# Order of the level-one parents' epilogue inside `run`, around the switch from the first group's pools to the second-level pools

A Trainium2 kernel in Tile, reviewed for correctness before it was run.

## The reference

~~~python
import numpy as np
import jax
import jax.numpy as jnp
def _softmax(x, axis=-1):
    return jax.nn.softmax(x, axis=axis)
def _gelu(x):
    return jax.nn.gelu(x, approximate=True)
def _silu(x):
    return jax.nn.silu(x)
def _sigmoid(x):
    return jax.nn.sigmoid(x)
def _layernorm(x, axis=-1, eps=1e-05):
    m = jnp.mean(x, axis=axis, keepdims=True)
    v = jnp.var(x, axis=axis, keepdims=True)
    return (x - m) / jnp.sqrt(v + eps)
def _scatter_add(tgt, idx, src, axis=0):
    return tgt.at[idx].add(src)
def _segment_sum(src, seg, n):
    return jax.ops.segment_sum(src, seg, n)
kernel_name = 'mk_adaln_ffn_d1_seqx_r4_e95f4a'
def setup_inputs(seed: int=0):
    np.random.seed(seed)
    _w = jnp.asarray
    def _rec_inputs():
        import jax
        import jax.numpy as jnp
        _rk = jax.random.key(seed)
        x = -7.109e-05 + 0.9999 * jax.random.normal(jax.random.fold_in(_rk, 1), (64, 64, 1024), jnp.float32)
        _lenS = 64 - jax.random.randint(jax.random.fold_in(_rk, 7), (64,), 0, max(1, 64 // 4) + 1, jnp.int32)
        _lenS2 = 64 - jax.random.randint(jax.random.fold_in(_rk, 8), (64,), 0, max(1, 64 // 4) + 1, jnp.int32)
        itok_B_0_15 = jax.random.randint(jax.random.fold_in(_rk, 11), (64,), 0, 16, jnp.int32)
        return (x, itok_B_0_15)
    x, itok_B_0_15 = _rec_inputs()
    def _L0_cond_setup():
        import jax, jax.numpy as jnp
        import numpy as np
        B, C, T = (64, 64, 1024)
        S, D = (16, 64)
        key = jax.random.key(seed)
        k1, k2, k3 = jax.random.split(key, 3)
        x = jax.random.normal(k1, (B, C, T), dtype=jnp.float32)
        condition = jax.random.randint(k2, (B,), 0, S, dtype=jnp.int64)
        bound = float(np.sqrt(6.0 / C))
        weights = jax.random.uniform(k3, (S, C, D), dtype=jnp.float32, minval=-bound, maxval=bound)
        return {'x': x, 'condition': condition, 'weights': weights}
    _L0_cond_all = _L0_cond_setup()
    _L0_cond_in = {k: v for k, v in _L0_cond_all.items() if k in ('weights',)}
    del _L0_cond_all
    def _L0_ffn_setup():
        import jax, jax.numpy as jnp
        import numpy as np
        BATCH, SEQ, D = (2, 512, 1024)
        K, TOPK, RANK = (64, 16, 16)
        ALPHA = 32.0
        SCALING = ALPHA / RANK
        key = jax.random.key(seed)
        k1, k2, k3, k4 = jax.random.split(key, 4)
        x = jax.random.normal(k1, (BATCH, SEQ, D), dtype=jnp.float32)
        A = jax.random.normal(k2, (K, RANK, D), dtype=jnp.float32) * 0.02
        B = jax.random.normal(k3, (K, D, RANK), dtype=jnp.float32) * 0.02
        Wr = jax.random.normal(k4, (K, D), dtype=jnp.float32) * 0.02
        return {'x': x, 'A': A, 'B': B, 'Wr': Wr}
    _L0_ffn_all = _L0_ffn_setup()
    _L0_ffn_in = {k: v for k, v in _L0_ffn_all.items() if k in ('A', 'B', 'Wr')}
    del _L0_ffn_all
    return {'x': x, 'itok_B_0_15': itok_B_0_15, 'L0_cond_weights': _L0_cond_in['weights'], 'L0_ffn_A': _L0_ffn_in['A'], 'L0_ffn_B': _L0_ffn_in['B'], 'L0_ffn_Wr': _L0_ffn_in['Wr']}
def reference(x, itok_B_0_15, L0_cond_weights, L0_ffn_A, L0_ffn_B, L0_ffn_Wr):
    import jax
    import jax.numpy as jnp
    def _L0_cond_ref(x, condition, weights):
        import jax, jax.numpy as jnp
        import numpy as np
        B, C, T = (64, 64, 1024)
        S, D = (16, 64)
        W = weights[condition]
        return jnp.einsum('bct,bcd->bdt', x, W)
    def _L0_ffn_ref(x, A, B, Wr):
        import jax, jax.numpy as jnp
        import numpy as np
        BATCH, SEQ, D = (2, 512, 1024)
        K, TOPK, RANK = (64, 16, 16)
        ALPHA = 32.0
        SCALING = ALPHA / RANK
        prefix = x.shape[:-1]
        xf = x.reshape(-1, x.shape[-1])
        N = xf.shape[0]
        scores = xf @ Wr.T
        top_vals, top_idx = jax.lax.top_k(scores, TOPK)
        gates = jax.nn.softmax(top_vals, axis=-1)
        G = jnp.zeros((N, K), xf.dtype).at[jnp.arange(N)[:, None], top_idx].set(gates)
        h = jnp.einsum('nd,krd->nkr', xf, A)
        out = jnp.einsum('nkr,kdr->nd', h * G[:, :, None], B)
        return (out * SCALING).reshape(*prefix, -1)
    x = x + _L0_ffn_ref(_L0_cond_ref(x, itok_B_0_15, L0_cond_weights), L0_ffn_A, L0_ffn_B, L0_ffn_Wr)
    return x
_drawn_inputs = setup_inputs
def setup_inputs(seed=0):
    import zlib
    import numpy as np
    out = dict(_drawn_inputs(seed))
    spreads = {}
    factors = {}
    for name, (base, spread) in spreads.items():
        noise = np.random.default_rng([zlib.crc32(name.encode()), seed]).standard_normal(out[name].shape)
        drawn = base * np.exp(spread * noise) if base else spread * noise
        out[name] = jnp.asarray(drawn.astype(out[name].dtype))
    for name, factor in factors.items():
        out[name] = (out[name] * factor).astype(out[name].dtype)
    return out
~~~

## The kernel before

This version deadlocked:

~~~text
DeadlockException: Deadlock detected!
Tile w_st_3_1613 (needed by I-1616, InstDMACopy from kernel.py::119) is waiting for a slot of tag 'w_st' of pool 'small' (bufs=2); all of that tag's slots are held by w_st_1_267, w_st_2_1106.
If the tiles on a line above must be live at the same time, raise bufs= for their tag or give some of them another tag.
  line 810, in kernel: with tile.TileContext(nc) as tc:
~~~

~~~python
from contextlib import ExitStack
import concourse.bass as bass
import concourse.tile as tile
from concourse import mybir
from concourse.bass import ds, ts
from concourse.masks import make_identity
from concourse._compat import with_exitstack
F32 = mybir.dt.float32
I32 = mybir.dt.int32
AF = mybir.ActivationFunctionType
ALU = mybir.AluOpType
PSUM = bass.MemoryType.PSUM
P = 128
BANK = 512
TOPK = 16
SCALING = 2.0
TAKEN = -3.0e38
TPG = 4
CH = 4
HN = TPG * P // 2
HALF = BANK // 2
RING = 11
KC = 16
@with_exitstack
def kernel_body(
    ctx: ExitStack,
    tc: tile.TileContext,
    x: bass.AP,
    x_t: bass.AP,
    cond: bass.AP,
    cw: bass.AP,
    a_t: bass.AP,
    b_t: bass.AP,
    wr_t: bass.AP,
    out: bass.AP,
):
    nc = tc.nc
    N, T = x.shape
    B = cond.shape[1]
    C, D = N // B, cw.shape[1]
    KR = b_t.shape[0] * b_t.shape[3] * b_t.shape[2]
    K = wr_t.shape[1]
    NT = N // P
    NG = NT // TPG
    HT = T // 2
    assert 2 * C == P and C == D and KR == T and HT == BANK == CH * P and TOPK == 16
    assert 2 * K == P and NT % TPG == 0
    const = ctx.enter_context(tc.tile_pool(name="const", bufs=1))
    blocks = ctx.enter_context(tc.tile_pool(name="blocks", bufs=1))
    extra = ctx.enter_context(tc.tile_pool(name="extra", bufs=3))
    xp = ctx.enter_context(tc.tile_pool(name="xp", bufs=1))
    small = ctx.enter_context(tc.tile_pool(name="small", bufs=2))
    acc = ctx.enter_context(tc.tile_pool(name="acc", bufs=8, space=PSUM))
    ctx.enter_context(tc.manual_schedule())
    apool = ctx.enter_context(tc.tile_pool(name="apool", bufs=1, side="right"))
    first_group = ctx.enter_context(ExitStack())
    bpool = first_group.enter_context(tc.tile_pool(name="bpool", bufs=1, side="right"))
    mp0 = first_group.enter_context(tc.tile_pool(name="mp0", bufs=5, side="right"))
    rp0 = first_group.enter_context(tc.tile_pool(name="rp0", bufs=3, side="right"))
    bsum = first_group.enter_context(tc.tile_pool(name="bsum", bufs=4, side="right"))
    def add(o, a, b):
        nc.vector.tensor_tensor(o, a, b, ALU.add)
    def sub(o, a, b):
        nc.vector.tensor_tensor(o, a, b, ALU.subtract)
    xq = {}
    def load_x(g: int, i: int, j: int, queue=nc.sync):
        t = xq[g, i, j] = xp.tile([P, CH, HN], F32, tag=f"x{i}{j}", name=f"x_{g}_{i}{j}")
        queue.dma_start(t, x_t[g, i, j])
    def load_block(name, src, r, c, pool, parts=1):
        t = pool.tile(src.shape[2:], F32, name=name)
        for k in range(parts):
            s = ts(k, CH // parts)
            nc.sync.dma_start(t[:, s, :], src[r, c][:, s, :])
        return t
    cond_b = const.tile([P, B], I32)
    load_x(0, 0, 0, nc.scalar)
    a11 = load_block("a11", a_t, 0, 0, apool, 2)
    nc.scalar.dma_start(cond_b, cond.to_broadcast([P, B]))
    load_x(0, 1, 0)
    a21 = load_block("a21", a_t, 1, 0, apool)
    load_x(0, 0, 1)
    load_x(0, 1, 1)
    a12 = load_block("a12", a_t, 0, 1, apool)
    wr_sb = bpool.tile([P, 2 * CH, K], F32, name="wr_sb")
    nc.sync.dma_start(wr_sb, wr_t.rearrange("(c p) k -> p c k", p=P))
    a22 = load_block("a22", a_t, 1, 1, apool)
    b12 = load_block("b12", b_t, 0, 1, bpool)
    b22 = load_block("b22", b_t, 1, 1, bpool)
    b11 = load_block("b11", b_t, 0, 0, bpool)
    b21 = load_block("b21", b_t, 1, 0, bpool)
    row_i = const.tile([P, 1], I32)
    nc.gpsimd.iota(row_i, [[0, 1]], base=0, channel_multiplier=1)
    row = const.tile([P, 1], F32)
    nc.vector.tensor_copy(row[:C], row_i[:C])
    nc.vector.tensor_scalar(row[C:], row_i[C:], float(C), None, ALU.subtract)
    idx = const.tile([P, NT], I32)
    for j in range(2):
        h = slice(j * C, (j + 1) * C)
        nc.vector.tensor_scalar(
            idx[h],
            cond_b[h].rearrange("p (n j) -> p n j", j=2)[:, :, j],
            float(C),
            row[h],
            ALU.mult,
            ALU.add,
        )
    ident = const.tile([P, P], F32)
    make_identity(nc, ident)
    idle = acc.tile([P, P], F32, tag="acc", name="idle")
    for _ in range(10):
        nc.tensor.matmul(idle, lhsT=ident, rhs=ident, start=True, stop=True)
    two_i = bpool.tile([P, K], F32, name="two_i")
    nc.vector.tensor_tensor(two_i, ident[:, 0:K], ident[:, K:P], ALU.add)
    ws = {}
    def gather(g: int):
        w_st = small.tile([P, TPG, D], F32, tag="w_st", name=f"w_st_{g}")
        for i in range(TPG):
            n = g * TPG + i
            nc.gpsimd.indirect_dma_start(
                out=w_st[:, i, :],
                out_offset=None,
                in_=cw,
                in_offset=bass.IndirectOffsetOnAxis(ap=idx[:, n : n + 1], axis=0),
            )
        ws[g] = w_st
    gather(0)
    hb = {
        (i, j): blocks.tile([P, CH, HN], F32, name=f"hb{i}{j}") for i in range(2) for j in range(2)
    }
    gg = blocks.tile([P, TPG * P], F32, name="gg")
    def scores_t(st):
        g = st["g"]
        s = acc.tile([P, 2, HN], F32, tag="acc", name=f"st_{g}")
        for h in range(2):
            for c in range(2 * CH):
                e = slice((c % 2) * K, (c % 2 + 1) * K)
                nc.tensor.matmul(
                    s[e, h, :],
                    lhsT=wr_sb[:, c, :],
                    rhs=xq[g, c // CH, h][:, c % CH, :],
                    start=(h == 0 and c < 2),
                    stop=(c >= 2 * CH - 2),
                    skip_group_check=True,
                )
        st_sb = bpool.tile([P, 2 * HN], F32, tag="st_sb", name=f"st_sb_{g}")
        nc.scalar.copy(st_sb, s.rearrange("p h n -> p (h n)"))
        st["st"] = st_sb
    def turn(st):
        g = st["g"]
        sp = acc.tile([P, TPG, K], F32, tag="acc", name=f"sp_{g}")
        for i in range(TPG):
            nc.tensor.matmul(
                sp[:, i, :], lhsT=st["st"][:, ts(i, P)], rhs=two_i, start=True, stop=True
            )
        zr = bpool.tile([P, TPG, K], F32, tag="zr", name=f"zr_{g}")
        nc.scalar.copy(zr, sp)
        st["zr"] = zr
    def scores(st):
        g = st["g"]
        sw = acc.tile([P, TPG, K], F32, tag="acc", name=f"sw_{g}")
        for i in range(TPG):
            for j in range(2):
                r = slice(j * C, (j + 1) * C)
                if "zr" in st:
                    nc.tensor.matmul(
                        sw[r, i, :],
                        lhsT=ws[g][r, i, :],
                        rhs=st["zr"][r, i, :],
                        start=True,
                        stop=True,
                    )
                    continue
                for k in range(2):
                    nc.tensor.matmul(
                        sw[r, i, ts(k, K // 2)].rearrange("p (d k) -> p d k", d=2),
                        lhsT=ws[g][r, i, :],
                        rhs=halves(st["z"][i // 2, k])[r, i % 2, :, HALF:],
                        start=True,
                        stop=True,
                    )
        scs = small.tile([P, TPG, K], F32, tag="sc", name=f"sc_{g}", bufs=1)
        nc.scalar.copy(scs, sw)
        st["sc"] = scs
    def route_top(st):
        g, scs = st["g"], st["sc"]
        top = small.tile([P, TPG, 16], F32, tag="tops", name=f"tops_{g}", bufs=1)
        neg = small.tile([P, TPG], F32, tag="negs", name=f"negs_{g}", bufs=1)
        e = small.tile([P, TPG, K], F32, tag="es", name=f"es_{g}", bufs=1)
        total = small.tile([P, TPG], F32, tag="totals", name=f"totals_{g}", bufs=1)
        inv = small.tile([P, TPG], F32, tag="invs", name=f"invs_{g}", bufs=1)
        for i in range(TPG):
            nc.vector.max(top[:, i, 0:8], scs[:, i, :])
        nc.vector.tensor_scalar(neg, top[:, :, 0], -1.0, None, ALU.mult)
        st.update(top=top, neg=neg, e=e, total=total, inv=inv)
    def exps(st, *tiles):
        for i in tiles:
            nc.scalar.activation(
                st["e"][:, i, :],
                st["sc"][:, i, :],
                AF.Exp,
                bias=st["neg"][:, i : i + 1],
                scale=1.0,
            )
    def rest(st, *tiles):
        g, top, e, total, inv = (st[k] for k in ("g", "top", "e", "total", "inv"))
        for i in tiles:
            left = small.tile([P, K], F32, tag="left", name=f"left_{g}_{i}", bufs=1)
            left2 = small.tile([P, K], F32, tag="left2", name=f"left2_{g}_{i}", bufs=1)
            nc.vector.match_replace(
                out=left,
                in_to_replace=top[:, i, 0:8],
                in_values=st["sc"][:, i, :],
                imm_value=TAKEN,
            )
            nc.vector.max(top[:, i, 8:16], left)
            nc.vector.match_replace(
                out=left2, in_to_replace=top[:, i, 8:16], in_values=left, imm_value=TAKEN
            )
            nc.vector.scalar_tensor_tensor(
                e[:, i, :],
                left2,
                TAKEN,
                e[:, i, :],
                ALU.is_le,
                ALU.mult,
                accum_out=total[:, i : i + 1],
            )
            if i + 1 == TPG:
                nc.vector.reciprocal(inv, total)
                nc.vector.tensor_scalar(inv, inv, SCALING, None, ALU.mult)
    def scaled(st):
        st["g2"] = []
        for i in range(TPG):
            g2 = small.tile([P, 2, K], F32, tag=f"g2_{i}", name=f"g2_{st['g']}_{i}", bufs=1)
            nc.scalar.activation(
                g2,
                st["e"][:, i, :].unsqueeze(1).to_broadcast([P, 2, K]),
                AF.Copy,
                scale=st["inv"][:, i : i + 1],
            )
            st["g2"].append(g2)
    def gates(st):
        gp = acc.tile([P, TPG, P], F32, tag="acc", name=f"gp_{st['g']}")
        for i in range(TPG):
            nc.tensor.transpose(gp[:, i, :], st["g2"][i].rearrange("p a k -> p (a k)"), ident)
        nc.scalar.copy(gg.rearrange("p (i n) -> p i n", n=P), gp)
    def halves(m):
        return m.rearrange("p s (d k) -> p s d k", d=2)
    def gated(st, i, j):
        g, z = st["g"], st["z"].pop((i, j))
        zp = [acc.tile([P, CH, 2, D], F32, tag="acc", name=f"zp_{g}_{i}{j}_{b}") for b in range(2)]
        for c in range(CH):
            for s in range(2):
                for b in range(2):
                    r = slice(b * C, (b + 1) * C)
                    for e in range(2):
                        nc.tensor.matmul(
                            zp[b][e * D : (e + 1) * D, c, s, :],
                            lhsT=halves(z)[r, s, c // 2, ds(c % 2 * P + e * D, D)],
                            rhs=ws[g][r, 2 * i + s, :],
                            start=True,
                            stop=True,
                        )
        def tokens(t):
            return t.rearrange("p c (s b d) -> p c s b d", s=2, b=2)
        g_ij = tokens(gg[:, ts(i, HN)].unsqueeze(1).to_broadcast([P, CH, HN]))
        for b in range(2):
            nc.vector.tensor_tensor(
                tokens(hb[j, i])[:, :, :, b, :], zp[b], g_ij[:, :, :, b, :], ALU.mult
            )
    def left_sums(l):
        l11, l12, l21, l22 = l[0, 0], l[1, 0], l[0, 1], l[1, 1]
        ops = {"p1": l11, "p2": l12, "p4": l22}
        def tile_of(p):
            ops[p] = extra.tile([P, CH, HN], F32, tag="ex", name=f"sum_{p}")
            return ops[p]
        def s3():
            sub(l21, l11, l21)
            ops["p7"] = l21
        def s2():
            sub(tile_of("p6"), l22, ops["p7"])
        def s1():
            add(tile_of("p5"), ops["p6"], l11)
        def s4():
            sub(tile_of("p3"), l12, ops["p6"])
        def s1_s2():
            add(tile_of("p5"), l21, l22)
            sub(tile_of("p6"), ops["p5"], l11)
        return ops, {"s1": s1, "s2": s2, "s3": s3, "s4": s4, "s1_s2": s1_s2}
    LEAVES = ("p1", "p2", "p3", "p6", "p4", "p7", "p5")
    STAY = ("p1", "p2", "p3", "p5")
    RAW = ("p1", "p2", "p3")
    ORDER = {
        "h": ("p1", "p2", "p4", "p6", "p7", "p5", "p3"),
        "o": ("p1", "p7", "p4", "p6", "p5", "p2", "p3"),
    }
    FIRST = {
        "h": ("p1", "p2", "p5", "p6", "p7", "p4", "p3"),
        "o": ("p1", "p7", "p6", "p2", "p5", "p4", "p3"),
    }
    WIDTH = {"h": HALF + KC, "o": HALF}
    def quads(t, w):
        return [[t[:, 2 * i : 2 * i + 2, ts(j, w)] for j in range(2)] for i in range(2)]
    leaf_d = {}
    for k in "ho":
        for j in ORDER[k]:
            for p in LEAVES:
                if k == "o" or p not in STAY:
                    leaf_d[k, j, p] = tc.dram_tile([P, 2, WIDTH[k]], F32, name=f"{k}_{j}_{p}")
    for j, (r, c) in {"p1": (0, 0), "p2": (1, 0), "p3": (1, 1)}.items():
        (q11, _), (q21, q22) = quads(b_t[r, c], HALF)
        leaf_d.update({("o", j, "p1"): q11, ("o", j, "p2"): q21, ("o", j, "p3"): q22})
    def leaf_steps(k, j, block, pool):
        (q11, q12), (q21, q22) = quads(block, WIDTH[k])
        made = {}
        def staged(name):
            t = pool.tile([P, 2 * (HALF + KC)], F32, tag="leaf", name=name)
            return t[:, : 2 * WIDTH[k]].rearrange("p (c k) -> p c k", c=2)
        def raw():
            for t, p in ((q11, "p1"), (q21, "p2"), (q22, "p3")):
                nc.sync.dma_start(leaf_d[k, j, p], t)
        def step(op_, p, a, b):
            def f():
                made[p] = staged(f"{k}s_{j}_{p}")
                op_(made[p], *(made[v] if isinstance(v, str) else v for v in (a, b)))
                nc.sync.dma_start(leaf_d[k, j, p], made[p])
            return f
        if k == "o":
            steps = [
                step(sub, "p5", q12, q11),
                step(sub, "p6", q22, "p5"),
                step(sub, "p4", q21, "p6"),
                step(sub, "p7", q22, q12),
            ]
            return steps if j in RAW else [raw] + steps
        stay.update({(k, j, "p1"): q11, (k, j, "p2"): q21, (k, j, "p3"): q22, (k, j, "p5"): q12})
        return [
            step(sub, "p7", q22, q12),
            lambda: sub(q12, q12, q11),
            step(sub, "p6", q22, q12),
            step(sub, "p4", q21, "p6"),
        ]
    parents, to_fetch, ring, stay = [], [], [], {}
    def order_of_use():
        for n in range(len(parents) + 1):
            for p in LEAVES:
                m = n - 1 if p in ("p3", "p4") else n
                if 0 <= m < len(parents):
                    par = parents[m]
                    if par["level"] == 2 and (par["kind"] == "o" or p not in STAY):
                        to_fetch.append((par["kind"], par["j"], p))
    def fetch():
        if to_fetch:
            key = to_fetch.pop(0)
            t = pools["bp"].tile([P, 2 * (HALF + KC)], F32, tag="b", name="l{}_{}_{}".format(*key))
            t = t[:, : 2 * WIDTH[key[0]]].rearrange("p (c k) -> p c k", c=2)
            nc.sync.dma_start(t, leaf_d[key])
            ring.append((key, t))
    def weights(k, j, p):
        if (k, j, p) in stay:
            return stay[k, j, p]
        key, t = ring.pop(0)
        assert key == (k, j, p)
        return t
    pools = {"mp": mp0, "rp": rp0}
    def parent(kind, st, j, level, left, whole, done):
        g = st["g"]
        par = {"kind": kind, "g": g, "j": j, "level": level, "done": done}
        width = WIDTH[kind] if g > 1 else HALF
        def begin():
            name = f"m_{g}_{kind}_{j}"
            if g and kind == "h":
                m = pools["zp"].tile([P, 2, 2 * (HALF + KC)], F32, tag="z", name=name)
            else:
                m = pools["mp"].tile([P, 2, BANK], F32, tag="m", name=name)
            v = halves(m)[:, :, :, :width]
            par.update(m=m, v=v, q=[[v[:, i, k, :] for k in range(2)] for i in range(2)])
            par.update(bank={}, val={}, width=width)
        def whole_w(c):
            w = whole[j][:, c, :]
            return w.rearrange("p (d k) -> p d k", d=2)[:, :, :HALF] if kind == "h" else w
        def half(s):
            par["bank"][s] = acc.tile([P, BANK], F32, tag="acc", name=f"{kind}_{g}_{j}_{s}")
            for c in range(CH):
                piece(s, c)
            copy_out(s)
        def copy_out(s):
            b = par["bank"][s].rearrange("p (d k) -> p d k", d=2)
            nc.scalar.copy(par["v"][:, s, :, :], b)
        def piece(s, c):
            nc.tensor.matmul(
                par["bank"][s],
                lhsT=left()[j][:, c, ts(s, P)],
                rhs=whole_w(c),
                start=c == 0,
                stop=c == CH - 1,
                skip_group_check=True,
            )
        def both():
            for s in range(2):
                par["bank"][s] = acc.tile([P, BANK], F32, tag="acc", name=f"{kind}_{g}_{j}_{s}")
            for c in range(CH):
                for s in range(2):
                    piece(s, c)
            for s in range(2):
                copy_out(s)
        def prepare():
            lp = pools["lp"]
            t1, t2, t3, t4 = (
                lp.tile([P, 2, P], F32, tag=n, name=f"l_{n}")
                for n in ("t1", "t2", "t3", "t4")
            )
            (l11, l21), (l12, l22) = quads(left()[j], P)
            add(t1, l21, l22)
            sub(t2, t1, l11)
            sub(t3, l11, l21)
            sub(t4, l12, t2)
            par["leaf"] = dict(p1=l11, p2=l12, p3=t4, p4=l22, p5=t1, p6=t2, p7=t3)
        def mm(bank, p, first):
            w, v = weights(kind, j, p), par["leaf"][p]
            for c in range(2):
                nc.tensor.matmul(
                    bank,
                    lhsT=v[:, c, :],
                    rhs=w[:, c, :width],
                    start=first and c == 0,
                    stop=c == 1,
                    skip_group_check=True,
                )
            if (kind, j, p) not in stay:
                fetch()
        par.update(begin=begin, half=half, both=both, prepare=prepare, mm=mm)
        return par
    def run(par, before, after, hooks):
        two = par and par["level"] == 2
        tail = before and before["level"] == 2
        def bank(n):
            par["bank"][n] = acc.tile(
                [P, par["width"]],
                F32,
                tag="acc",
                name=f"{par['kind']}_{par['g']}_{par['j']}_{n}",
            )
            return par["bank"][n]
        def copied(n):
            lt = pools["lt"].tile(
                [P, HALF + KC], F32, tag=n, name=f"l_{n}", bufs=2 if n == "a" else 1
            )
            par["val"][n] = lt[:, : par["width"]]
            nc.scalar.copy(par["val"][n], par["bank"]["x"])
        def part(pr, i, j, n, v):
            add(pr["q"][i][j], pr["bank"][n], pr["val"][v])
        def third():
            before["mm"](before["bank"]["x"], "p3", False)
            nc.scalar.copy(before["q"][0][1], before["bank"]["x"])
        def fourth():
            before["mm"](before["bank"]["w"], "p4", False)
            part(before, 1, 0, "w", "a")
        if par:
            par["begin"]()
        if two:
            par["mm"](bank("x"), "p1", True)
            copied("r1")
            par["mm"](bank("y"), "p2", True)
            part(par, 0, 0, "y", "r1")
        elif par and hooks["both"]:
            par["both"]()
        elif par:
            par["half"](0)
        if tail:
            third()
        if two:
            par["mm"](par["bank"]["x"], "p6", False)
            copied("a")
        if tail:
            fourth()
        for f in hooks["mid"]:
            f()
        if after and after["level"] == 2:
            after["prepare"]()
        for f in hooks["late"]:
            f()
        if two:
            par["mm"](bank("w"), "p7", True)
            par["mm"](par["bank"]["x"], "p5", False)
            copied("b")
            part(par, 1, 1, "w", "b")
        elif par and not hooks["both"]:
            par["half"](1)
        if before:
            before["done"](before["m"], before["v"])
        for f in hooks["end"]:
            f()
    def finish(par, st):
        o, q = st["os"][0, 1], par["q"]
        for s, k, v in ((0, 0, q[0][0]), (1, 1, q[1][1]), (0, 1, par["val"]["b"]), (1, 0, par["val"]["a"])):
            add(o[:, s, ts(k, HALF)], o[:, s, ts(k, HALF)], v)
        z = acc.tile([P, HALF], F32, tag="acc", name="last_z")
        for s, k, p, b, queue in ((0, 1, "p3", z, nc.sync), (1, 0, "p4", par["bank"]["w"], nc.scalar)):
            par["mm"](b, p, p == "p3")
            add(o[:, s, ts(k, HALF)], b, o[:, s, ts(k, HALF)])
            queue.dma_start(out[ts(st["g"] * TPG + s, P), ts(1, BANK)], o[:, s, :])
    def z_parents(st, order, levels, whole):
        st["z"] = {}
        held, m_, v_ = set(), {}, {}
        def acc_to(a, b):
            add(v_[a], v_[a], v_[b])
        def done(j):
            def f(m, v):
                m_[j], v_[j] = m, v
                held.add(j)
                if j == "p2":
                    acc_to("p2", "p1")
                    st["z"][0, 0] = m
                elif j == "p6":
                    acc_to("p1", "p6")
                elif j == "p3":
                    acc_to("p1", "p3")
                    st["z"][0, 1] = m_["p1"]
                if j == "p7":
                    assert "p6" in held
                    acc_to("p7", "p1")
                if {"p7", "p4"} <= held and (1, 0) not in held:
                    held.add((1, 0))
                    acc_to("p4", "p7")
                    st["z"][1, 0] = m_["p4"]
                if {"p7", "p4", "p5"} <= held and (1, 1) not in held:
                    held.add((1, 1))
                    acc_to("p7", "p5")
                    st["z"][1, 1] = m_["p7"]
                    acc_to("p1", "p5")
            return f
        return [
            parent("h", st, j, n, lambda: st["x_ops"], whole, done(j))
            for j, n in zip(order, levels)
        ]
    def load_res(st, *quarters):
        g = st["g"]
        st.setdefault("os", {})
        for i, j in quarters:
            o = st["os"][i, j] = pools["rp"].tile([P, 2, BANK], F32, tag="o", name=f"o_{g}_{i}{j}")
            nc.sync.dma_start(
                o,
                x[ds((g * TPG + 2 * i) * P, 2 * P), ts(j, BANK)].rearrange("(s p) t -> p s t", p=P),
            )
    def o_parents(st, order, levels, whole):
        g = st["g"]
        m_ = {}
        def into(i, j, t, last=False):
            o = st["os"][i, j]
            add(o, o, t)
            if last:
                nc.sync.dma_start(
                    out[ds((g * TPG + 2 * i) * P, 2 * P), ts(j, BANK)].rearrange(
                        "(s p) t -> p s t", p=P
                    ),
                    o,
                )
        def late():
            if {"p2", "p5", "p4"} <= m_.keys():
                into(0, 1, m_["p5"])
        def done(j):
            def f(m, v):
                m_[j] = m
                if j == "p1":
                    into(0, 0, m)
                elif j == "p2":
                    into(0, 0, m, True)
                    late()
                elif j == "p6":
                    add(m_["p1"], m_["p1"], m)
                    into(1, 0, m_["p1"], {"p7", "p4"} <= m_.keys())
                elif j == "p4":
                    into(1, 0, m, {"p7", "p6"} <= m_.keys())
                    late()
                elif j == "p7":
                    into(1, 1, m)
                    into(1, 0, m, {"p4", "p6"} <= m_.keys())
                elif j == "p5":
                    assert {"p6", "p7"} <= m_.keys()
                    add(m, m, m_["p1"])
                    into(1, 1, m, True)
                    late()
                else:
                    into(0, 1, m, True)
            return f
        return [
            parent("o", st, j, n, lambda: st["h_ops"], whole, done(j))
            for j, n in zip(order, levels)
        ]
    at2 = apool.tile([P, CH, 2 * (HALF + KC)], F32, name="at2")
    at3 = apool.tile([P, CH, 2 * (HALF + KC)], F32, name="at3")
    at4 = apool.tile([P, CH, 2 * (HALF + KC)], F32, name="at4")
    ar = {"p1": a11, "p2": a21, "p3": a22, "p4": at4, "p5": a12, "p6": at2, "p7": at3}
    bt2 = bpool.tile([P, CH, BANK], F32, name="bt2")
    bt3 = bpool.tile([P, CH, BANK], F32, name="bt3")
    br = {"p1": b11, "p2": b21, "p3": b22, "p4": b21, "p5": b12, "p6": bt2, "p7": bt3}
    sts = [{"g": g} for g in range(NG)]
    for k, g in (
        [("h", 0), ("o", 0), ("h", 1)]
        + [(k, n) for g in range(2, NG) for k, n in (("h", g), ("o", g - 1))]
        + [("o", NG - 1)]
    ):
        st = sts[g]
        order = (ORDER if g else FIRST)[k]
        st[k] = len(parents)
        if k == "h":
            lv = {0: (1,) * 7, 1: (1, 1, 2, 2, 2, 2, 2)}.get(g, (2,) * 7)
            parents += z_parents(st, order, lv, ar)
        else:
            parents += o_parents(st, order, (2,) * 7 if g else (1,) * 7, br)
    order_of_use()
    hooks = [{"mid": [], "late": [], "end": [], "both": False} for _ in parents + [None]]
    hooks[0]["both"] = True
    def at(n, when, f, *args):
        hooks[n][when].append(lambda: f(*args))
    def x_operands(st):
        l = {(i, j): xq[st["g"], i, j] for i in range(2) for j in range(2)}
        st["x_ops"], st["x_sums"] = left_sums(l)
    def h_operands(st):
        st["h_ops"], st["h_sums"] = left_sums(hb)
    def sums(st, which, *steps):
        for s in steps:
            st[which][s]()
    def a_sums(which):
        t1, t2, t3, t4 = a12, at2, at3, at4
        if which == 1:
            sub(t1, a12, a11)
        elif which == 2:
            sub(t2, a22, t1)
        elif which == 3:
            sub(t3, t2, a11)
        else:
            sub(t4, a21, t2)
    def b_sums(which):
        if which == 1:
            sub(b12, b12, b11)
        elif which == 2:
            sub(bt2, b22, b12)
        elif which == 3:
            sub(bt3, bt2, b11)
        else:
            sub(b21, b21, bt2)
    def steps_of(lst, n):
        for _ in range(n):
            if lst:
                lst.pop(0)()
    b_steps = [
        f for j in ("p2", "p1", "p3", "p5", "p6", "p7", "p4") for f in leaf_steps("o", j, br[j], bsum)
    ]
    a_steps = [f for j in ("p5", "p6", "p7", "p4", "p3") for f in leaf_steps("h", j, ar[j], bsum)]
    late_steps = []
    def a_leaf(j):
        late_steps.extend(leaf_steps("h", j, ar[j], pools["al"]))
    def second_level():
        first_group.close()
        for n, b in (("bp", RING), ("lp", 2), ("lt", 2), ("zp", 6), ("mp", 3), ("rp", 4), ("al", 2)):
            pools[n] = ctx.enter_context(tc.tile_pool(name=n, bufs=b, reuse_waits="tile"))
    def fetches(n):
        for _ in range(n):
            fetch()
    st, nxt = sts[0], sts[1]
    h, o = st["h"], st["o"]
    x_operands(st)
    a_sums(1)
    sums(st, "x_sums", "s1_s2")
    a_sums(2)
    at(h + 1, "mid", a_sums, 3)
    at(h + 1, "end", scores_t, st)
    at(h + 1, "end", sums, st, "x_sums", "s3")
    at(h + 2, "mid", turn, st)
    at(h + 2, "mid", a_sums, 4)
    at(h + 2, "end", scores, st)
    at(h + 3, "mid", route_top, st)
    at(h + 3, "mid", sums, st, "x_sums", "s4")
    at(h + 3, "end", exps, st, 0, 1, 2, 3)
    at(h + 4, "mid", rest, st, 0, 1, 2, 3)
    at(h + 4, "end", scaled, st)
    at(h + 4, "end", b_sums, 1)
    at(h + 5, "mid", gates, st)
    at(h + 5, "mid", gated, st, 0, 0)
    at(h + 5, "end", b_sums, 2)
    at(h + 6, "mid", b_sums, 3)
    at(h + 6, "end", h_operands, st)
    at(o, "mid", gated, st, 1, 0)
    at(o, "mid", sums, st, "h_sums", "s3")
    at(o, "end", gated, st, 1, 1)
    at(o, "end", sums, st, "h_sums", "s2")
    at(o + 1, "mid", gated, st, 0, 1)
    at(o + 2, "mid", sums, st, "h_sums", "s1")
    at(o + 3, "mid", sums, st, "h_sums", "s4")
    at(o + 4, "mid", b_sums, 4)
    for k, n in ((h + 4, 2), (h + 5, 5), (h + 6, 1), (o + 1, 4), (o + 3, 4), (o + 5, 4)):
        at(k, "end", steps_of, a_steps, n)
    for k, n in ((h + 6, 4), (o, 1), (o + 1, 3), (o + 2, 6), (o + 3, 3), (o + 4, 5), (o + 5, 2)):
        at(k, "end", steps_of, b_steps, n)
    at(o + 6, "mid", steps_of, b_steps, 5)
    at(o + 6, "end", steps_of, b_steps, 99)
    at(h + 1, "mid", gather, 1)
    for i, j in ((0, 0), (1, 0), (0, 1), (1, 1)):
        at(o, "end", load_x, 1, i, j)
    at(o + 2, "mid", x_operands, nxt)
    at(o + 2, "mid", scores_t, nxt)
    at(o + 3, "mid", turn, nxt)
    at(o + 3, "end", sums, nxt, "x_sums", "s3")
    at(o + 4, "mid", scores, nxt)
    at(o + 4, "end", route_top, nxt)
    at(o + 5, "mid", exps, nxt, 0, 1)
    at(o + 5, "end", exps, nxt, 2, 3)
    at(o + 6, "late", rest, nxt, 0)
    st = nxt
    h, o = st["h"], st["o"]
    at(h + 0, "mid", fetches, 5)
    at(h + 0, "end", fetches, 5)
    at(h + 1, "mid", fetches, RING - 10)
    for n in range(3):
        at(h + n, "late", rest, st, n + 1)
    at(h + 3, "mid", scaled, st)
    at(h + 3, "end", gates, st)
    at(h + 6, "mid", gated, st, 0, 0)
    at(h + 6, "mid", gated, st, 1, 0)
    at(h + 8, "mid", gated, st, 1, 1)
    at(h + 8, "mid", gated, st, 0, 1)
    at(h + 2, "end", a_leaf, "p1")
    at(h + 3, "mid", a_leaf, "p2")
    for n in range(8):
        at(h + 3 + n // 2, ("late", "end")[n % 2], steps_of, late_steps, 1)
    for st in sts[2:]:
        n = st["h"] + 7
        last = st["g"] + 1 == NG
        at(n + 1, "mid", scores, st)
        at(n + 1, "late", route_top, st)
        at(n + 2, "mid", exps, st, 0, 1)
        at(n + 2, "end", exps, st, 2, 3)
        for i in range(TPG):
            at(n + (3 + i // 2 if last else 4 + i), ("late", "end")[last and i % 2], rest, st, i)
        at(n + (5 if last else 8), "mid", scaled, st)
        at(n + (5 if last else 8), "late", gates, st)
        m = n + (5 if last else 8)
        at(m, "end", gated, st, 0, 0)
        at(m, "end", gated, st, 1, 0)
        m = n + (7 if last else 9)
        at(m, "mid", gated, st, 1, 1)
        at(m, "mid", gated, st, 0, 1)
    QUARTERS = ((1, 0), (1, 1), (0, 0), (0, 1))
    for st in sts:
        g, h, o = st["g"], st["h"], st["o"]
        if not g:
            at(h + 2, "mid", load_res, st, (0, 0), (1, 1), (1, 0))
            at(o + 5, "mid", load_res, st, (0, 1))
        else:
            if g > 1:
                at(h - 1, "mid", x_operands, st)
                at(h + 1, "mid" if g == 2 else "late", sums, st, "x_sums", "s3")
            at(h + 1, "end", sums, st, "x_sums", "s2")
            at(h + 2, "end", sums, st, "x_sums", "s1")
            at(h + 3, "end", sums, st, "x_sums", "s4")
            at(o - 2, "end", h_operands, st)
            at(o - 1, "end", sums, st, "h_sums", "s3")
            at(o + 0, "end", sums, st, "h_sums", "s2")
            at(o + 1, "end", sums, st, "h_sums", "s1")
            at(o + 2, "end", sums, st, "h_sums", "s4")
            for k, q in enumerate(QUARTERS):
                at(o - 2 + k if g + 1 == NG else o - 4, "mid", load_res, st, q)
            if g + 1 < NG:
                at(h + 3, "mid", gather, g + 1)
                at(h + 3, "end", load_x, g + 1, 0, 0)
                at(h + 4, "end", load_x, g + 1, 1, 0)
                at(h + 5, "mid", load_x, g + 1, 1, 1)
                at(h + 6, "mid", load_x, g + 1, 0, 1)
    for n, par in enumerate(parents):
        if n == sts[1]["h"]:
            second_level()
        after = parents[n + 1] if n + 1 < len(parents) else None
        run(par, parents[n - 1] if n else None, after, hooks[n])
    finish(parents[-1], sts[-1])
_OUT = (64, 64, 1024)
def kernel(x, itok_B_0_15, L0_cond_weights, L0_ffn_A, L0_ffn_B, L0_ffn_Wr):
    import numpy as np
    import concourse.bacc as bacc
    from concourse.bass_utils import run_bass_kernel_spmd
    B, C, T = x.shape
    K, R, _ = L0_ffn_A.shape
    rows = np.asarray(x).reshape(B * C, T)
    def in_blocks(*ts_):
        parts = [t.reshape(2, CH, P, 2, 2, -1).transpose(0, 3, 2, 1, 4, 5) for t in ts_]
        return np.concatenate(parts, -1).reshape(2, 2, P, CH, -1)
    laid = {
        "x": rows,
        "x_t": rows.reshape(-1, 2, HN, 2, CH, P).transpose(0, 3, 1, 5, 4, 2),
        "cond": np.asarray(itok_B_0_15).reshape(1, B),
        "cw": np.asarray(L0_cond_weights).reshape(-1, L0_cond_weights.shape[2]),
        "a_t": in_blocks(
            np.asarray(L0_ffn_A).transpose(2, 1, 0).reshape(T, R * K), np.asarray(L0_ffn_Wr).T
        ),
        "b_t": in_blocks(np.asarray(L0_ffn_B).transpose(2, 0, 1).reshape(R * K, T)),
        "wr_t": np.asarray(L0_ffn_Wr).T,
    }
    nc = bacc.Bacc("TRN2", target_bir_lowering=False, num_devices=1)
    arrays, args = {}, []
    for name, a in laid.items():
        a = np.ascontiguousarray(a)
        arrays[f"in_{name}_dram"] = a
        args.append(
            nc.dram_tensor(
                f"in_{name}_dram", a.shape, mybir.dt.from_np(a.dtype), kind="ExternalInput"
            ).ap()
        )
    out = nc.dram_tensor("out_dram", (B * C, T), F32, kind="ExternalOutput").ap()
    with tile.TileContext(nc) as tc:
        kernel_body(tc, *args, out)
    r = run_bass_kernel_spmd(nc, [arrays], core_ids=[0])
    return r.results[0]["out_dram"].reshape(_OUT)
~~~

## The change

The earlier build deadlocked near the point where `first_group` closes and the second-level pools take over its SBUF. The change runs the `done` step of a level-one predecessor right after the first half of the next parent, ahead of the `mid` and `late` hooks. The last residual add and output DMA of group 0 are then queued before the weight fetches that want the same memory. Level-two predecessors keep their epilogue at the end of the step.

~~~diff
--- before.py
+++ after.py
@@ -466,8 +466,10 @@
         elif par and hooks["both"]:
             par["both"]()
         elif par:
             par["half"](0)
+        if before and not tail:
+            before["done"](before["m"], before["v"])
         if tail:
             third()
         if two:
             par["mm"](par["bank"]["x"], "p6", False)
@@ -486,9 +488,9 @@
             copied("b")
             part(par, 1, 1, "w", "b")
         elif par and not hooks["both"]:
             par["half"](1)
-        if before:
+        if tail:
             before["done"](before["m"], before["v"])
         for f in hooks["end"]:
             f()
     def finish(par, st):
~~~

## The check

The check is the build for the chip, then a run in the instruction-level simulator with its race detector on. The run must end, and the outputs must be finite and agree with the reference within bounds. The ways it can end:

A. it passes
B. a data race: two accesses to the same memory (SBUF, PSUM or DRAM) that nothing orders, a PSUM bank conflict among them
C. a semaphore race: a wait that different increments can meet, or an increment or clear that is not ordered with a wait and can change what the wait sees
D. deadlock or hang: instructions wait on each other for ever, whether the build finds the cycle, the simulator stops, or the run times out
E. NaN or inf turns up in an output or on the way
F. wrong values: finite, but they differ from the reference by more than the check allows
G. a read of memory that was never written or still holds another tile's data, or an access out of bounds
H. the build refuses the kernel: no space, an operand or instruction that the hardware rules do not allow, or a check of the builder such as low-precision accumulation
I. the chip stops the program with an error

## The review, before the run

Numbering: N = 4096, so NG = 8. Parents are h0 = 0–6, o0 = 7–13, h1 = 14–20, h2 = 21–27, o1 = 28–34. Parents 0–15 are level 1, so the change acts in steps 1–16.

**The old deadlock.** `second_level()` runs before step 14, but parent 13's `done` still uses `m` (mp0) and `o_0_01` (rp0).
- The left pools take about 55,072 B, `apool` 60,928 B and the first group 96,000 B. About 1 KB of 208 KiB is left.
- Five `bp` slots of 2176 B cover `bsum` (8704 B) and reach into rp0.
- The fifth fetch in step 14 `mid` could therefore wait for `o_0_01`, whose output DMA stood behind it on `nc.sync`.
- PE then starves, `gated(st1)` never runs, and `w_st_1` stays held. That fits the message.
- Now the add and the DMA precede the fetches. ScalarE's copy into `zp` may wait for that add, but the add needs only step 13's copies. This cycle is closed.

**Moved `done` calls.**
- h0: `z` entries (0,0), (1,0), (1,1), (0,1) are set in steps 2, 6, 6, 7. They are popped in 5, 7, 7, 8. Safe.
- o0: `os[0,1]` is loaded in step 12 `mid` and first used by p4's `late()` in step 13. Safe.
- mp0 (5 slots): p6 is free after step 4, p2 after step 5, p5 after step 6. Safe.

**Other slots, in trace order.**
- `zp` 6: p6 is released before p3 begins. Safe.
- `mp` 3, `rp` 4, `extra` 3, `lp` 2, `lt` "a" 2: each reuse follows the last access. Safe.
- `xp`: each `load_x` follows the last use of its quarter. Safe.
- `w_st`: `w_st_1` is last read in step 22 and `gather(3)` is in step 24. Safe.
- PSUM: x, w and the `zp` pairs stay within 8 banks. Safe.

**Least trusted: the DRAM leaves of `("h","p1")` and `("h","p2")`.** `a_steps` writes only p5, p6, p7, p4, p3. The p1 and p2 leaves come from `late_steps`, one step per hook:
- p1: p7 at 17 `late`, the q12 update at 17 `end`, p6 at 18 `late`, p4 at 18 `end`.
- p2: p7 at 19 `late`, the q12 update at 19 `end`, p6 at 20 `late`, p4 at 20 `end`.

`order_of_use` gives two fetches for step 16 and three for each of steps 17 to 27. Fetches 12–14 belong to n = 20, and number 15 is `("h","p1","p6")`, for parent 21. Eleven fetches are issued by step 15 (`5 + 5 + RING-10`), and each consumed leaf issues one more. The fourth consumption is `before["mm"](…, "p4", …)` in `fourth()` of step 17, so fetch 15 is traced there. Its leaf is first written at 18 `late`.

| fetch | leaf | read traced | first write |
|---|---|---|---|
| 15 | p1,p6 | 17 `fourth` | 18 `late` |
| 17 | p1,p7 | 18 p6 | 17 `late` (good) |
| 18 | p2,p6 | 18 `fourth` | 20 `late` |
| 19 | p1,p4 | 18 p7 | 18 `end` |
| 20 | p2,p7 | 19 p6 | 19 `late` |
| 22 | p2,p4 | 19 p7 | 20 `end` |

Tile derives dependencies from trace order. These are reads with no earlier writer, and the later writes wait for them. No race appears, but five leaves are loaded from `dram_tile`s that hold nothing. The `assert key == (k, j, p)` checks only names. The simulator fills unwritten memory with NaN, and fetch 15 loads it for parent 21's p6 product. The change does not touch this, and the old deadlock hid it.

If the scheduler gives a DRAM tile its place only at its first write, fetch 15 would instead block `nc.sync` ahead of that write. That would deadlock again with the same `w_st_3` line. An explicit uninitialised-read report is also possible.

**Races and semaphores.** Tile generates all waits, and the moved calls are ordinary traced instructions. No operand shape or dtype changes.

Chances: A 3%, B 2%, C 1%, D 20%, E 42%, F 6%, G 23%, H 2%, I 1%.

Forecast: E

## The result

The version produced NaN or inf.

~~~text
NonfiniteError: h_p1_p6_165 has 69632 nan elements, 100%
~~~

## The repair

A later version passed the same check. Against the failing version:

~~~diff
--- before.py
+++ after.py
@@ -19,7 +19,7 @@
 CH = 4
 HN = TPG * P // 2
 HALF = BANK // 2
-RING = 11
+RING = 13
 KC = 16
 @with_exitstack
 def kernel_body(
@@ -310,11 +310,13 @@
     for j, (r, c) in {"p1": (0, 0), "p2": (1, 0), "p3": (1, 1)}.items():
         (q11, _), (q21, q22) = quads(b_t[r, c], HALF)
         leaf_d.update({("o", j, "p1"): q11, ("o", j, "p2"): q21, ("o", j, "p3"): q22})
-    def leaf_steps(k, j, block, pool):
+    def leaf_steps(k, j, block, pool, tag="leaf"):
         (q11, q12), (q21, q22) = quads(block, WIDTH[k])
         made = {}
         def staged(name):
-            t = pool.tile([P, 2 * (HALF + KC)], F32, tag="leaf", name=name)
+            if tag == "z":
+                return pool.tile([P, 2, 2 * (HALF + KC)], F32, tag=tag, name=name)[:, :, : WIDTH[k]]
+            t = pool.tile([P, 2 * (HALF + KC)], F32, tag=tag, name=name)
             return t[:, : 2 * WIDTH[k]].rearrange("p (c k) -> p c k", c=2)
         def raw():
             for t, p in ((q11, "p1"), (q21, "p2"), (q22, "p3")):
@@ -653,10 +655,10 @@
     a_steps = [f for j in ("p5", "p6", "p7", "p4", "p3") for f in leaf_steps("h", j, ar[j], bsum)]
     late_steps = []
     def a_leaf(j):
-        late_steps.extend(leaf_steps("h", j, ar[j], pools["al"]))
+        late_steps.extend(leaf_steps("h", j, ar[j], pools["zp"], "z"))
     def second_level():
         first_group.close()
-        for n, b in (("bp", RING), ("lp", 2), ("lt", 2), ("zp", 6), ("mp", 3), ("rp", 4), ("al", 2)):
+        for n, b in (("bp", RING), ("lp", 2), ("lt", 2), ("zp", 6), ("mp", 3), ("rp", 4)):
             pools[n] = ctx.enter_context(tc.tile_pool(name=n, bufs=b, reuse_waits="tile"))
     def fetches(n):
         for _ in range(n):
@@ -714,7 +716,7 @@
     h, o = st["h"], st["o"]
     at(h + 0, "mid", fetches, 5)
     at(h + 0, "end", fetches, 5)
-    at(h + 1, "mid", fetches, RING - 10)
+    at(h + 1, "end", fetches, RING - 10)
     for n in range(3):
         at(h + n, "late", rest, st, n + 1)
     at(h + 3, "mid", scaled, st)
@@ -723,10 +725,11 @@
     at(h + 6, "mid", gated, st, 1, 0)
     at(h + 8, "mid", gated, st, 1, 1)
     at(h + 8, "mid", gated, st, 0, 1)
-    at(h + 2, "end", a_leaf, "p1")
-    at(h + 3, "mid", a_leaf, "p2")
-    for n in range(8):
-        at(h + 3 + n // 2, ("late", "end")[n % 2], steps_of, late_steps, 1)
+    at(h + 1, "mid", a_leaf, "p1")
+    at(h + 2, "mid", a_leaf, "p2")
+    for n in (1, 2):
+        at(h + n, "mid" if n == 1 else "late", steps_of, late_steps, 2)
+        at(h + n, "end", steps_of, late_steps, 2)
     for st in sts[2:]:
         n = st["h"] + 7
         last = st["g"] + 1 == NG
~~~

## Which parts matter

Each of these was run through the same check:

- only the part of the repair at lines 22 to 22 (from `RING = 11`) of the failing version: was refused by the build ("ValueError: Not enough space for pool "al" with 4.25 kb per partition, max_allocated=0 in MemoryType.SB. There was 1.1875 kb per partition left /   Pool allocated at kernel.py:660 /   line 813, in kernel: kernel_body(tc, *args, out)")
- only the part of the repair at lines 313 to 313 (from `def leaf_steps(k, j, block, pool):`) of the failing version: produced NaN or inf, as before
- only the part of the repair at lines 717 to 717 (from `at(h + 1, "mid", fetches, RING - 10)`) of the failing version: produced NaN or inf, as before
- only the part of the repair at lines 726 to 729 (from `at(h + 2, "end", a_leaf, "p1")`) of the failing version: passed the check

## Why

**Fault.** The four-line schedule of the late leaves comes too late for the ring of prefetched weights:

`at(h + 2, "end", a_leaf, "p1")`
`at(h + 3, "mid", a_leaf, "p2")`
`for n in range(8):`
`at(h + 3 + n // 2, ("late", "end")[n % 2], steps_of, late_steps, 1)`

Here `h` is 14. One late step runs per hook, from step 17 `late` to step 20 `end`. For `("h","p1")` the p7 leaf is written at 17 `late`, p6 at 18 `late` and p4 at 18 `end`. For `("h","p2")` p7 is written at 19 `late`, p6 at 20 `late` and p4 at 20 `end`. `a_steps` covers only p5, p6, p7, p4 and p3, so nothing else writes these leaves.

**Read side.** `order_of_use` puts two fetches under n = 16 and three under each of n = 17 to 20, which makes 14. Number 15 is `("h","p1","p6")`, for parent 21.

Eleven fetches are issued by step 15 (5 + 5 + `RING - 10`). Each fetched leaf that `mm` consumes then issues one more:
- Step 16 consumes p6 and p7, which issues 12 and 13.
- Step 17 consumes its p6, which issues 14.
- `fourth()` of step 17 consumes parent 16's p4, which issues 15.

That read precedes its write at 18 `late` in the order of the code. With no earlier writer of the leaf there is no write for it to wait on, and the later write waits for the read.

**Message.** A leaf of kind "h" holds 128 × 2 × 272 = 69632 elements. The message counts 69632 NaN, 100%, in `h_p1_p6_165`. That is a whole leaf not yet written, and it is the first of the five that the same count finds loaded too early: p6 and p4 of p1, and p6, p7 and p4 of p2.

**The change under review.** It did not create this schedule. The version before it stopped in the build, so no run reached these loads. The build now ends. That fits the moved `done` having removed the deadlock, but the exact old cycle is not shown by a run.

**Repair.** The lines 726 to 729 alone passed. They trace the four p1 steps in step 15 (`mid` and `end`) and the four p2 steps in step 16 (`late` and `end`). All writes now precede fetch 15 in step 17, so each load has a writer to wait for. The in-place update of `q12` stays legal: the level-one parents 14 and 15 finish with the whole `a11` and `a21` in steps 14 and 15. This cures the order; it does not merely quiet the check.

**The other parts.**
- `RING = 13` alone was refused for space. Two more slots cost 2 × 2176 B = 4.25 kb, the size of `al`. A deeper ring would also bring fetch 15 forward, to step 16's p7, so it needs the earlier writes rather than replacing them.
- The new `tag` parameter alone gave NaN as before, since no caller uses it.
- Moving the eleventh fetch from `mid` to `end` of step 15 alone gave NaN as before. The total by step 16 is unchanged.
- Staging in `zp` and dropping `al` fit as payment for the larger ring. They were not run alone and are not needed for the pass.

**Not settled.** The message does not say at which instruction the NaN was noticed. How far it would have spread was not run.

## On a chip

Yes. By the order in the code, the five loads would take whatever those DRAM bytes held before, so parents 21 and 22 would probably use wrong weights and group 2 would probably come out wrong, perhaps finite and with no error. This rests on the code; nothing shown says what unwritten DRAM holds on the chip.

## The review in hindsight

The review named the cause and the letter. The deciding step was numbering the fetches against the late steps: "fetch 15 is traced there. Its leaf is first written at 18 `late`." The tool then named that very leaf, `h_p1_p6`.

It also separated the change from the fault: "The change does not touch this, and the old deadlock hid it." The repair agrees, since the four lines that pass alone lie far from the changed ones.

The review followed the NaN on into "parent 21's p6 product"; the message names the DRAM leaf itself and mentions no product.

It left 20% on a deadlock, and named the case that the place of a DRAM tile is given only at its first write. The run went on to report NaN, so that did not happen here.

## What to carry to other kernels

When a prefetch ring reads buffers that the same kernel writes, number the fetches and compare the place of each one in the code with the place of every write it needs. Dependencies follow the order of the code, so a load traced before its only write does not wait for that write, and an assert on keys does not notice. A deeper ring moves the loads earlier, so recount when its depth changes. When a change removes a deadlock, review the code behind it too, because no run of the deadlocked version has reached it.
